# A change to a kernel

A Trainium2 kernel in Tile for eight cores. Each change is traced through the code before it is run; then its result is given, and at the end why.

## The inputs

From the reference program:

~~~python
kernel_name = 'mk_xattn_ffn_d1_seqx_r8_83caf0'
~~~

The reference program's inputs, by name, type and shape, before any split over the cores:

~~~text
x: bfloat16 [32, 64, 512]
ctx_4096: bfloat16 [32, 64, 512]
L0_xattn_Wq: bfloat16 [512, 64]
L0_xattn_Wk: bfloat16 [512, 64]
L0_xattn_Wv: bfloat16 [512, 64]
L0_xattn_Wo: bfloat16 [64, 512]
L0_xattn_bo: bfloat16 [64]
L0_xattn_g: bfloat16 [1, 64, 1]
L0_ffn_U_top: bfloat16 [512, 64]
L0_ffn_S_top: bfloat16 [64]
L0_ffn_Vh_top: bfloat16 [64, 512]
L0_ffn_U_tail: bfloat16 [512, 448]
L0_ffn_S_tail: bfloat16 [448]
L0_ffn_Vh_tail: bfloat16 [448, 512]
L0_ffn_U_tail_r: bfloat16 [512, 4]
L0_ffn_S_tail_r: bfloat16 [4]
L0_ffn_Vh_tail_r: bfloat16 [4, 512]
L0_ffn_alpha: bfloat16 [64]
L0_ffn_beta: bfloat16 [64]
L0_ffn_D: bfloat16 [4]
L0_ffn_R: bfloat16 [4, 4]
L0_ffn_bias: bfloat16 [512]
~~~

## The kernel

This version passes the check below.

~~~python
import concourse.bass as bass
import concourse.tile as tile
from concourse import mybir
from concourse.libnrt import PhysicalAddress
from concourse.replica_groups import get_dma_mask_from_physical, logical_to_physical_core_id
BF = mybir.dt.bfloat16
F32 = mybir.dt.float32
AF = mybir.ActivationFunctionType
ALU = mybir.AluOpType
AX = mybir.AxisListType
ET = mybir.EngineType
ALL = ("core_a", "core_b", "hbm")
def input_shard_spec():
    return {
        "x": (ALL, None, None),
        "ctx_4096": (ALL, None, None),
        "L0_ffn_U_top": (ALL, None),
        "L0_ffn_U_tail": (ALL, None),
        "L0_ffn_U_tail_r": (ALL, None),
    }
def kernel(tc: tile.TileContext, ins: dict, outs: list) -> None:
    nc = tc.nc
    out = outs[0]
    I = {k.replace("L0_xattn_", "").replace("L0_ffn_", ""): v for k, v in ins.items()}
    with (
        nc.allow_low_precision("bf16 intermediates"),
        nc.allow_non_contiguous_dma("small parameter vectors"),
        tc.tile_pool(name="per", bufs=1) as per,
        tc.tile_pool(name="wk", bufs=2) as wkp,
        tc.tile_pool(name="lg", bufs=2, space=bass.MemoryType.PSUM) as lgp,
        tc.tile_pool(name="acc", bufs=2, space=bass.MemoryType.PSUM) as accp,
        tc.tile_pool(name="atp", bufs=1, space=bass.MemoryType.PSUM) as atp,
        tc.tile_pool(name="smp", bufs=1, space=bass.MemoryType.PSUM) as smp,
        tc.manual_schedule(),
    ):
        def T(name, shape, dt=BF):
            return per.tile(shape, dt, name=name)
        def acc(dt=F32, n=512):
            return accp.tile([128, n], dt, name="acc" if dt == F32 else "accb", tag="acc")
        V_, S_, G_, A_, P_ = nc.vector, nc.sync, nc.gpsimd, nc.scalar, nc.tensor
        ctx = [T(f"ctx{P}", [128, 512]) for P in range(2)]
        xin = [T(f"xin{P}", [128, 512]) for P in range(2)]
        wk, wq, wv = (T(n, [128, 4, 64]) for n in ("wk", "wq", "wv"))
        wo = T("wo", [64, 512])
        V = T("V", [128, 4, 512])
        U = T("U", [64, 512])
        Vr = T("Vr", [4, 512])
        Rm = T("Rm", [4, 4])
        sS = T("sS", [128, 4])
        sab = T("sab", [64, 2])
        sr = T("sr", [4, 2])
        g_bc = T("g_bc", [128, 64])
        bo_r = T("bo_r", [1, 64])
        bias_bc = T("bias_bc", [128, 512])
        def pair(t, P):
            return t[2 * P:2 * P + 2, :, :].rearrange("b c n -> (b c) n")
        def rows(w):
            return w[:, :].rearrange("(j p) c -> p j c", p=128)
        ident = T("ident", [128, 128])
        sel2 = T("sel2", [128, 2])
        ones = T("ones", [128, 1])
        one_r = T("one_r", [1, 128])
        c512 = T("c512", [128, 128])
        mhalf = T("mhalf", [128, 8], F32)
        wobd = T("wobd", [128, 4, 2, 64])
        Gbd = T("Gbd", [128, 8, 128])
        warm = T("warm", [128, 512])
        UrT = T("UrT", [4, 64])
        sums = smp.tile([128, 512], F32, name="sums")
        V_.memset(warm[:], 0.0)
        V_.memset(ones[:], 1.0)
        V_.memset(one_r[:], 1.0)
        V_.memset(sel2[:], 0.0)
        V_.memset(sel2[0:64, 0:1], 1.0)
        V_.memset(sel2[64:128, 1:2], 1.0)
        V_.memset(mhalf[:], -0.5)
        V_.memset(c512[:], 1.0 / 512)
        V_.memset(wobd[:], 0.0)
        V_.memset(Gbd[:], 0.0)
        G_.memset(ident[:], 0.0)
        G_.affine_select(out=ident[:], in_=ident[:], compare_op=ALU.not_equal, fill=1.0, base=0, pattern=[[-1, 128]], channel_multiplier=1)
        S_.dma_start(out=wk[:], in_=rows(I["Wk"]))
        A_.dma_start(out=ctx[0][:], in_=pair(I["ctx_4096"], 0))
        S_.dma_start(out=xin[0][:], in_=pair(I["x"], 0))
        A_.dma_start(out=wq[:], in_=rows(I["Wq"]))
        S_.dma_start(out=xin[1][:], in_=pair(I["x"], 1))
        A_.dma_start(out=wo[:], in_=I["Wo"][:, :])
        S_.dma_start(out=wv[:], in_=rows(I["Wv"]))
        A_.dma_start(out=ctx[1][:], in_=pair(I["ctx_4096"], 1))
        G_.dma_start(out=sS[0:64, 0:1], in_=I["S_top"][:].unsqueeze(1))
        G_.dma_start(out=sab[:, 0:1], in_=I["alpha"][:].unsqueeze(1))
        G_.dma_start(out=sab[:, 1:2], in_=I["beta"][:].unsqueeze(1))
        G_.dma_start(out=sS[64:128, 0:1], in_=I["S_tail"][0:64].unsqueeze(1))
        G_.dma_start(out=sS[:, 1:4], in_=I["S_tail"][64:448].rearrange("(j p) -> p j", p=128))
        S_.dma_start(out=U[:, 0:64], in_=I["U_top"][:, :])
        S_.dma_start(out=U[:, 64:512], in_=I["U_tail"][:, :])
        S_.dma_start(out=V[:, 1:4, :], in_=I["Vh_tail"][64:448, :].rearrange("(j p) n -> p j n", p=128))
        S_.dma_start(out=V[0:64, 0, :], in_=I["Vh_top"][:, :])
        S_.dma_start(out=V[64:128, 0, :], in_=I["Vh_tail"][0:64, :])
        S_.dma_start(out=sr[:, 0:1], in_=I["S_tail_r"][:].unsqueeze(1))
        S_.dma_start(out=sr[:, 1:2], in_=I["D"][:].unsqueeze(1))
        S_.dma_start(out=Rm[:], in_=I["R"][:, :])
        S_.dma_start(out=UrT[:], in_=I["U_tail_r"][:, :].rearrange("o r -> r o"))
        S_.dma_start(out=Vr[:], in_=I["Vh_tail_r"][:, :])
        S_.dma_start(out=bo_r[:], in_=I["bo"][:].unsqueeze(0))
        S_.dma_start(out=g_bc[:], in_=I["g"][0, :, 0].partition_broadcast(128))
        S_.dma_start(out=bias_bc[:], in_=I["bias"][:].partition_broadcast(128))
        xn = [T(f"xn{P}", [128, 512]) for P in range(2)]
        xc = [T(f"xc{P}", [128, 512]) for P in range(2)]
        xb = [T(f"xb{P}", [128, 512]) for P in range(2)]
        mv = T("mv", [128, 2, 2], F32)
        vpe = T("vpe", [128, 2], F32)
        rstd1 = T("rstd1", [128, 2], F32)
        def ln1_stats(P):
            st = wkp.tile([128, 6], F32, name="st")
            V_.bn_stats(out=st[:], in_=xin[P][:])
            V_.bn_aggr(out=mv[:, P, :], in_=st[:])
            V_.tensor_scalar(vpe[:, P:P + 1], mv[:, P, 1:2], 1e-5, None, op0=ALU.add)
            G_.tensor_tensor(rstd1[:, P:P + 1], vpe[:, P:P + 1], mhalf[:, 0:1], op=ALU.pow)
        def ln1_apply(P):
            V_.tensor_scalar(xn[P][:], xin[P][:], mv[:, P, 0:1], rstd1[:, P:P + 1], op0=ALU.subtract, op1=ALU.mult)
        def x_side(P):
            G_.tensor_scalar(xc[P][:], xin[P][:], mv[:, P, 0:1], None, op0=ALU.subtract)
            G_.tensor_tensor(xb[P][:], xin[P][:], bias_bc[:], op=ALU.add)
        def transpose_dup(w, name):
            ps = acc(BF)
            for j in range(4):
                for d in range(2):
                    P_.transpose(ps[64 * d:64 * d + 64, j * 128:(j + 1) * 128], w[:, j, :], ident[:])
            t = T(name, [128, 512])
            V_.tensor_copy(t[:], ps[:])
            return t
        def transpose4(src, name):
            ps = acc(BF)
            for c in range(4):
                P_.transpose(ps[:, c * 128:(c + 1) * 128], src[:, c * 128:(c + 1) * 128], ident[:])
            t = T(name, [128, 512])
            V_.tensor_copy(t[:], ps[:])
            return t
        lgt = {}
        et = {}
        def logits(tile_id):
            kind, P, i = tile_id
            ps = lgp.tile([128, 2, 512], F32, name="lg", tag="lg")
            for b in range(2):
                r = slice(64 * b, 64 * b + 64)
                if kind == "k":
                    P_.matmul(ps[:, b, :], lhsT=ctx[P][r, i * 128:(i + 1) * 128], rhs=wkT[r, :], start=True, stop=True)
                else:
                    P_.matmul(ps[:, b, :], lhsT=wqT[r, i * 128:(i + 1) * 128], rhs=xn[P][r, :], start=True, stop=True)
            lgt[tile_id] = ps
        def expo(tile_id):
            kind, P, i = tile_id
            t = T(f"e{kind}{P}{i}", [128, 2, 512])
            A_.activation(t[:], lgt[tile_id][:], AF.Exp)
            et[tile_id] = t
        aps = [None, None]
        AT = [None, None]
        MT = [None, None]
        kinv = T("kinv", [128, 2, 8], F32)
        Rall = T("Rall", [128, 2, 4, 16])
        pn = [[None] * 4 for _ in range(2)]
        def k_acc(P, c):
            if c == 0:
                aps[P] = atp.tile([128, 512], F32, name="aps")
            for b in range(2):
                P_.matmul(aps[P][64 * b:64 * b + 64, :], lhsT=ctxT[P][:, c * 128 + 64 * b:c * 128 + 64 * b + 64], rhs=et["k", P, c][:, b, :], start=(c == 0), stop=(c == 3))
        def k_evict(P):
            t = T(f"AT{P}", [128, 512])
            A_.copy(t[:], aps[P][:])
            AT[P] = t
        def k_sum(P, c):
            sps = sums[:, 128 + 8 * P:136 + 8 * P]
            for j in range(4):
                for b in range(2):
                    P_.matmul(sps[:, j * 2 + b:j * 2 + b + 1], lhsT=et["k", P, c][:, b, j * 128:(j + 1) * 128], rhs=ones[:], start=False, stop=(c == 3), skip_group_check=True)
            if c == 3:
                V_.reciprocal(kinv[:, P, :], sps[:, 0:8])
        def make_MT(P):
            mps = acc()
            for h in range(8):
                pr = slice(64 * (h % 2), 64 * (h % 2) + 64)
                P_.matmul(mps[pr, (h // 2) * 128:(h // 2) * 128 + 128], lhsT=AT[P][:, h * 64:(h + 1) * 64], rhs=Gbd[:, h, :], start=True, stop=True)
            t = T(f"MT{P}", [128, 4, 2, 64])
            V_.tensor_tensor(t[:].rearrange("p j b o -> p (j b) o"), mps[:].rearrange("p (k o) -> p k o", o=64), kinv[:, P, :].unsqueeze(2).broadcast_to([128, 8, 64]), op=ALU.mult)
            MT[P] = t
        def q_sum(P, j):
            sps = sums[:, (P * 4 + j) * 16:(P * 4 + j) * 16 + 16]
            for b in range(2):
                for c in range(4):
                    k = (b * 4 + c) * 2
                    P_.matmul(sps[:, k:k + 2], lhsT=et["q", P, j][:, b, c * 128:(c + 1) * 128], rhs=sel2[:], start=False, stop=True, skip_group_check=True)
            V_.reciprocal(Rall[:, P, j, :], sps[:, 0:16])
        def q_norm(P, j):
            bps = accp.tile([128, 2, 512], BF, name="bps", tag="acc")
            for b in range(2):
                for c in range(4):
                    for hp in range(2):
                        k = (b * 4 + c) * 2 + hp
                        P_.transpose(bps[64 * hp:64 * hp + 64, b, c * 128:(c + 1) * 128], Rall[:, P, j, k:k + 1].broadcast_to([128, 64]), ident[:])
            t = T(f"p{P}{j}", [128, 2, 512])
            V_.tensor_tensor(t[:], et["q", P, j][:], bps[:], op=ALU.mult)
            pn[P][j] = t
        fps_ = [None, None]
        def final(P, js):
            if fps_[P] is None:
                fps_[P] = acc() if P == 0 else lgp.tile([128, 2, 512], F32, name="lg", tag="lg")[:, 0, :]
                P_.matmul(fps_[P][:], lhsT=one_r[:], rhs=bo_r[:].unsqueeze(1).broadcast_to([1, 8, 64]), start=True, stop=False, skip_group_check=True)
            for j in js:
                for c in range(4):
                    for b in range(2):
                        k = c * 128 + b * 64
                        P_.matmul(fps_[P][:, k:k + 64], lhsT=pn[P][j][:, b, c * 128:(c + 1) * 128], rhs=MT[P][:, j, b, :], start=False, stop=(j == 3 and c == 3 and b == 1), skip_group_check=True)
        def k3(t):
            return t.rearrange("p (k o) -> p k o", o=64)
        x2_, at_, sq2_ = [None, None], [None, None], [None, None]
        rn_, og_, rs_, xa_, z_, ab_ = {}, {}, {}, {}, {}, {}
        def t1(P, act_sqrt):
            fps = fps_[P]
            sq = wkp.tile([128, 512], BF, name="sq")
            A_.activation(sq[:], fps[:], AF.Square)
            og = wkp.tile([128, 512], BF, name="og")
            V_.tensor_tensor(k3(og[:]), k3(fps[:]), g_bc[:].unsqueeze(1).broadcast_to([128, 8, 64]), op=ALU.mult)
            ss = wkp.tile([128, 8], F32, name="ss")
            V_.tensor_reduce(ss[:], k3(sq[:]), axis=AX.X, op=ALU.add)
            V_.tensor_scalar(ss[:], ss[:], 1e-24, 1.0 / 64, op0=ALU.max, op1=ALU.mult)
            rn = wkp.tile([128, 8], F32, name="rn")
            if act_sqrt:
                sr_ = wkp.tile([128, 8], F32, name="srt")
                A_.activation(sr_[:], ss[:], AF.Sqrt)
                V_.reciprocal(rn[:], sr_[:])
            else:
                G_.tensor_tensor(rn[:], ss[:], mhalf[:], op=ALU.pow)
            rn_[P], og_[P] = rn, og
        def t2(P):
            at = wkp.tile([128, 512], BF, name="at")
            V_.tensor_tensor(k3(at[:]), k3(og_[P][:]), rn_[P][:].unsqueeze(2).broadcast_to([128, 8, 64]), op=ALU.mult)
            x2 = wkp.tile([128, 512], BF, name="x2")
            V_.tensor_tensor(x2[:], at[:], xT[P][:], op=ALU.add)
            sq2 = wkp.tile([128, 512], BF, name="sq2")
            x2_[P], at_[P], sq2_[P] = x2, at, sq2
        def t3(P):
            x2, at, sq2 = x2_[P], at_[P], sq2_[P]
            A_.activation(sq2[:], x2[:], AF.Square)
            if P == 0:
                zps, abps = atp.tile([128, 512], F32, name="aps"), acc(BF)
            else:
                zps = lgp.tile([128, 2, 512], F32, name="lg", tag="lg")[:, 0, :]
                abps = acc(BF)
            sps = sums[:, 144 + 2 * P:146 + 2 * P]
            for c in range(4):
                cs = slice(c * 128, (c + 1) * 128)
                P_.matmul(zps[:], lhsT=x2[:, cs], rhs=wall[:, :, c * 64:(c + 1) * 64], start=(c == 0), stop=(c == 3))
            for src, k in ((x2, 0), (sq2, 1)):
                for c in range(4):
                    cs = slice(c * 128, (c + 1) * 128)
                    P_.matmul(sps[:, k:k + 1], lhsT=src[:, cs], rhs=ones[:], start=False, stop=(c == 3), skip_group_check=True)
            for c in range(4):
                cs = slice(c * 128, (c + 1) * 128)
                P_.transpose(abps[:, cs], at[:, cs], ident[:])
            z_[P], ab_[P] = zps, abps
        def t4(P, act_sqrt):
            sps = sums[:, 144 + 2 * P:146 + 2 * P]
            ms = wkp.tile([128, 2], F32, name="ms")
            V_.tensor_scalar(ms[:], sps[:, 0:2], 1.0 / 512, None, op0=ALU.mult)
            nv = wkp.tile([128, 1], F32, name="nv")
            V_.scalar_tensor_tensor(nv[:], ms[:, 0:1], ms[:, 0:1], ms[:, 1:2], op0=ALU.mult, op1=ALU.subtract)
            rs = wkp.tile([128, 1], F32, name="rs")
            vv = wkp.tile([128, 1], F32, name="vv")
            nw = wkp.tile([128, 1], F32, name="nw")
            V_.tensor_scalar(nw[:], nv[:], 0.0, -1e-5, op0=ALU.min, op1=ALU.add)
            if act_sqrt:
                A_.activation(vv[:], nw[:], AF.Sqrt, scale=-1.0)
            else:
                G_.tensor_scalar(vv[:], nw[:], -1.0, None, op0=ALU.mult)
                G_.tensor_tensor(rs[:], vv[:], mhalf[:, 0:1], op=ALU.pow)
            xa = wkp.tile([128, 512], BF, name="xa")
            V_.tensor_tensor(xa[:], ab_[P][:], xb[P][:], op=ALU.add)
            if act_sqrt:
                V_.reciprocal(rs[:], vv[:])
            rs_[P], xa_[P] = rs, xa
        def t5(P):
            V_.scalar_tensor_tensor(y[P][:], z_[P][:], rs_[P][:], xa_[P][:], op0=ALU.mult, op1=ALU.add)
        def make_G1():
            wops = acc(BF)
            for j in range(4):
                P_.transpose(wops[:, j * 64:(j + 1) * 64], wo[:, j * 128:(j + 1) * 128], ident[0:64, 0:64])
            for h in range(2):
                pr = slice(64 * h, 64 * h + 64)
                V_.tensor_scalar(wobd[pr, :, h, :], wops[pr, 0:256].rearrange("p (j o) -> p j o", o=64), 0.125, None, op0=ALU.mult)
        def make_G2():
            gps = acc()
            for j in range(4):
                for d in range(2):
                    P_.matmul(gps[64 * d:64 * d + 64, j * 128:(j + 1) * 128], lhsT=wv[:, j, :], rhs=wobd[:, j, :, :].rearrange("p a o -> p (a o)"), start=True, stop=True)
            Gs = T("Gs", [128, 8, 64])
            V_.tensor_copy(Gs[:], gps[:].rearrange("p (h o) -> p h o", o=64))
            for b in range(2):
                pr = slice(64 * b, 64 * b + 64)
                G_.tensor_copy(Gbd[pr, :, 64 * b:64 * b + 64], Gs[pr, :, :])
        W = {}
        def weff_s():
            s1 = T("s1", [128, 4], F32)
            G_.tensor_copy(s1[:], sS[:])
            tmp = T("tmp", [64, 1], F32)
            G_.tensor_tensor(tmp[:], sS[0:64, 0:1], sab[:, 0:1], op=ALU.mult)
            G_.tensor_tensor(tmp[:], tmp[:], sab[:, 1:2], op=ALU.add)
            G_.tensor_scalar(s1[0:64, 0:1], tmp[:], 0.0, None, op0=ALU.max)
            W["s1"] = s1
        def weff_s2():
            BdT = T("BdT", [4, 64])
            srr = T("srr", [4, 1], F32)
            G_.tensor_scalar(srr[:], sr[:, 1:2], 0.0, None, op0=ALU.max)
            G_.tensor_tensor(srr[:], srr[:], sr[:, 0:1], op=ALU.mult)
            G_.tensor_scalar(BdT[:], UrT[:], srr[:], None, op0=ALU.mult)
            W["BdT"] = BdT
        def weff_1():
            s1 = W["s1"]
            ups = acc(BF)
            for j in range(4):
                P_.transpose(ups[:, j * 64:(j + 1) * 64], U[:, j * 128:(j + 1) * 128], ident[0:64, 0:64])
            UT = T("UT", [128, 4, 64])
            V_.tensor_tensor(UT[:], ups[:, 0:256].rearrange("p (j o) -> p j o", o=64), s1[:].unsqueeze(2).broadcast_to([128, 4, 64]), op=ALU.mult)
            W["UT"] = UT
        def weff_2a():
            BdT = W["BdT"]
            P_.matmul(sums[0:4, 256:320], lhsT=Rm[:], rhs=BdT[:], start=False, stop=True, skip_group_check=True)
            BRT = T("BRT", [4, 64])
            V_.tensor_copy(BRT[:], sums[0:4, 256:320])
            W["BRT"] = BRT
        def weff_2(its):
            UT, BRT = W["UT"], W["BRT"]
            if 0 in its:
                W["wps"] = acc()
            wps = W["wps"]
            for it in its:
                for j in (1, 2, 3, 0):
                    P_.matmul(wps[:, it * 64:(it + 1) * 64], lhsT=V[:, j, it * 128:(it + 1) * 128], rhs=UT[:, j, :], start=(j == 1), stop=False)
                P_.matmul(wps[:, it * 64:(it + 1) * 64], lhsT=Vr[:, it * 128:(it + 1) * 128], rhs=BRT[:], start=False, stop=True)
            if 3 not in its:
                return
            wsb = T("wsb", [128, 4, 64])
            V_.tensor_copy(wsb[:].rearrange("p a o -> p (a o)"), wps[:, 0:256])
            W["wsb"] = wsb
        def weff_3():
            wsb = W["wsb"]
            cmps = sums[:, 192:256]
            for it in range(4):
                P_.matmul(cmps[:, 0:64], lhsT=c512[:], rhs=wsb[:, it, :], start=False, stop=(it == 3), skip_group_check=True)
            V_.tensor_tensor(wc[:].rearrange("p (a o) -> p a o", o=64), wsb[:], cmps[:, 0:64].unsqueeze(1).broadcast_to([128, 4, 64]), op=ALU.subtract)
        wc = T("wc", [128, 256])
        wall = T("wall", [128, 8, 256])
        recv = T("recv", [128, 7, 2, 512])
        y = [T(f"y{P}", [128, 512]) for P in range(2)]
        ov = out[:, :, :].rearrange("(r q b) c n -> (b c) r q n", q=2, b=2)
        groups = [list(range(8))]
        with tc.collective(replica_groups=groups, shared_outs=[wall[:], recv[:]], sems=3) as cc:
            def gather_w():
                inc = cc.remote_dma_broadcast_einops(wall[:], wc[:], remote_sem=cc.sems[0], repeat="R p f -> S p R f")
                cc.wait_inc(cc.sems[0], inc, acquire=[wall[:]])
            def send(P):
                for arm in tc.SwitchCoreId([ET.Pool, ET.SP], n=128):
                    rank = arm.logical % 8
                    base = arm.logical - rank
                    tgt = PhysicalAddress.from_phys(logical_to_physical_core_id(base, 0))
                    if rank != 0:
                        mask = get_dma_mask_from_physical(arm.pa.phys, tgt.phys)
                        cc.remote_dma(recv[:, rank - 1, P, :], y[P][:], remote_sem=cc.sems[1 + P], pid=tgt.pnc, routing_id=tgt.rid, dma_engine_mask=mask)
                    else:
                        tot = 0
                        for r in range(1, 8):
                            src = logical_to_physical_core_id(base + r, 0)
                            tot += bin(get_dma_mask_from_physical(src, tgt.phys)).count("1")
                        nc.sync.dma_start(out=ov[:, 0, P, :], in_=y[P][:])
                        cc.wait_inc(cc.sems[1 + P], tot, acquire=[recv[:, :, P, :]])
                        nc.sync.dma_start(out=ov[:, 1:8, P, :], in_=recv[:, :, P, :])
            def setT(lst, P, src, name):
                return lambda: lst.__setitem__(P, transpose4(src[P], name))
            def keep_warm(n, w=512):
                t = lgp.tile([128, 2, 512], F32, name="lg", tag="lg")
                for _ in range(n):
                    P_.matmul(t[:, 0, 0:w], lhsT=warm[:, 0:128], rhs=warm[:, 0:w], start=True, stop=True)
            keep_warm(4)
            P_.matmul(sums[:, 511:512], lhsT=warm[:, 0:128], rhs=ones[:], start=True, stop=True, skip_group_check=True)
            ctxT = [None, None]
            xT = [None, None]
            order = [("k", 0, 0), ("k", 0, 1), ("q", 0, 0), ("k", 0, 2), ("q", 0, 1), ("k", 0, 3), ("q", 0, 2), ("k", 1, 0),
                     ("q", 0, 3), ("k", 1, 1), ("q", 1, 0), ("k", 1, 2), ("q", 1, 1), ("k", 1, 3), ("q", 1, 2), ("q", 1, 3)]
            wkT = transpose_dup(wk, "wkT")
            ln1_stats(0)
            ctxT[0] = transpose4(ctx[0], "ctxT0")
            logits(order[0])
            wqT = transpose_dup(wq, "wqT")
            logits(order[1])
            ln1_apply(0)
            weff_s()
            ex = {
                0: [lambda: ln1_stats(1)],
                1: [setT(ctxT, 1, ctx, "ctxT1"), make_G1, lambda: ln1_apply(1)],
                2: [make_G2, weff_s2],
                4: [weff_1, weff_2a],
                6: [lambda: weff_2([0, 1])],
                7: [lambda: weff_2([2, 3]), lambda: k_evict(0)],
                8: [lambda: make_MT(0), weff_3, gather_w, lambda: x_side(0)],
                10: [setT(xT, 0, xc, "xT0"), lambda: final(0, [0, 1]), lambda: x_side(1)],
                11: [lambda: final(0, [2, 3])],
                12: [lambda: t1(0, False), setT(xT, 1, xc, "xT1")],
                14: [lambda: k_evict(1), lambda: t2(0), lambda: make_MT(1)],
            }
            for i, t in enumerate(order):
                expo(t)
                if i + 2 < len(order):
                    logits(order[i + 2])
                if t[0] == "k":
                    k_acc(*t[1:])
                else:
                    q_sum(*t[1:])
                if i and order[i - 1][0] == "q":
                    q_norm(*order[i - 1][1:])
                if t[0] == "k":
                    k_sum(*t[1:])
                for f in ex.get(i, []):
                    f()
            dummy = T("dummy", [128, 1], F32)
            A_.activation(dummy[:], ones[:], AF.Sqrt)
            final(1, [0, 1, 2])
            q_norm(1, 3)
            final(1, [3])
            t3(0)
            t1(1, True)
            t4(0, False)
            t5(0)
            send(0)
            keep_warm(4)
            t2(1)
            t3(1)
            t4(1, True)
            t5(1)
            send(1)
~~~

## The check

Each version is built for the chip and then run in the instruction-level simulator with its race detector on. The run must end, and the outputs must be finite and agree with the reference within bounds. A version can fail by a data race, a semaphore race, a deadlock, NaN or inf, wrong values, a read of memory that it has not written, or a refusal by the build. The simulator fills memory that was never written with NaN and refuses most reads of bytes that still belong to an earlier tile. Tile gives a tile its slot at its first write; tiles of one tag take their slots in the order in which the code first writes them, while other ready work may be reordered; a deadlock over slots is found when the kernel is built.

## Change 1, to the kernel above

~~~diff
--- before.py
+++ after.py
@@ -119,8 +119,9 @@
             G_.tensor_tensor(rstd1[:, P:P + 1], vpe[:, P:P + 1], mhalf[:, 0:1], op=ALU.pow)
         def ln1_apply(P):
             V_.tensor_scalar(xn[P][:], xin[P][:], mv[:, P, 0:1], rstd1[:, P:P + 1], op0=ALU.subtract, op1=ALU.mult)
-        def x_side(P):
+        def x_c(P):
             G_.tensor_scalar(xc[P][:], xin[P][:], mv[:, P, 0:1], None, op0=ALU.subtract)
+        def x_b(P):
             G_.tensor_tensor(xb[P][:], xin[P][:], bias_bc[:], op=ALU.add)
         def transpose_dup(w, name):
             ps = acc(BF)
@@ -141,13 +142,19 @@
         et = {}
         def logits(tile_id):
             kind, P, i = tile_id
-            ps = lgp.tile([128, 2, 512], F32, name="lg", tag="lg")
-            for b in range(2):
-                r = slice(64 * b, 64 * b + 64)
-                if kind == "k":
+            if kind == "k":
+                ps = lgp.tile([128, 2, 512], F32, name="lg", tag="lg")
+                for b in range(2):
+                    r = slice(64 * b, 64 * b + 64)
                     P_.matmul(ps[:, b, :], lhsT=ctx[P][r, i * 128:(i + 1) * 128], rhs=wkT[r, :], start=True, stop=True)
-                else:
-                    P_.matmul(ps[:, b, :], lhsT=wqT[r, i * 128:(i + 1) * 128], rhs=xn[P][r, :], start=True, stop=True)
+            else:
+                hf, jp = divmod(i, 2)
+                ps = lgp.tile([128, 2, 512], F32, name="lg", tag="lg")
+                for jj in range(2):
+                    for b in range(2):
+                        r = slice(64 * b, 64 * b + 64)
+                        j = jp * 2 + jj
+                        P_.matmul(ps[:, b, jj * 256:(jj + 1) * 256], lhsT=wqT[r, j * 128:(j + 1) * 128], rhs=xn[P][r, hf * 256:(hf + 1) * 256], start=True, stop=True)
             lgt[tile_id] = ps
         def expo(tile_id):
             kind, P, i = tile_id
@@ -184,81 +191,98 @@
             t = T(f"MT{P}", [128, 4, 2, 64])
             V_.tensor_tensor(t[:].rearrange("p j b o -> p (j b) o"), mps[:].rearrange("p (k o) -> p k o", o=64), kinv[:, P, :].unsqueeze(2).broadcast_to([128, 8, 64]), op=ALU.mult)
             MT[P] = t
-        def q_sum(P, j):
-            sps = sums[:, (P * 4 + j) * 16:(P * 4 + j) * 16 + 16]
-            for b in range(2):
-                for c in range(4):
-                    k = (b * 4 + c) * 2
-                    P_.matmul(sps[:, k:k + 2], lhsT=et["q", P, j][:, b, c * 128:(c + 1) * 128], rhs=sel2[:], start=False, stop=True, skip_group_check=True)
-            V_.reciprocal(Rall[:, P, j, :], sps[:, 0:16])
-        def q_norm(P, j):
+        def q_sum(P, i):
+            sps = sums[:, (P * 4 + i) * 16:(P * 4 + i) * 16 + 16]
+            e = et["q", P, i]
+            for m in range(8):
+                P_.matmul(sps[:, 2 * m:2 * m + 2], lhsT=e[:, m // 4, (m % 4) * 128:(m % 4 + 1) * 128], rhs=sel2[:], start=False, stop=True, skip_group_check=True)
+            V_.reciprocal(Rall[:, P, i, :], sps[:, 0:16])
+        def q_norm(P, i):
             bps = accp.tile([128, 2, 512], BF, name="bps", tag="acc")
-            for b in range(2):
-                for c in range(4):
-                    for hp in range(2):
-                        k = (b * 4 + c) * 2 + hp
-                        P_.transpose(bps[64 * hp:64 * hp + 64, b, c * 128:(c + 1) * 128], Rall[:, P, j, k:k + 1].broadcast_to([128, 64]), ident[:])
-            t = T(f"p{P}{j}", [128, 2, 512])
-            V_.tensor_tensor(t[:], et["q", P, j][:], bps[:], op=ALU.mult)
-            pn[P][j] = t
-        fps_ = [None, None]
-        def final(P, js):
-            if fps_[P] is None:
-                fps_[P] = acc() if P == 0 else lgp.tile([128, 2, 512], F32, name="lg", tag="lg")[:, 0, :]
-                P_.matmul(fps_[P][:], lhsT=one_r[:], rhs=bo_r[:].unsqueeze(1).broadcast_to([1, 8, 64]), start=True, stop=False, skip_group_check=True)
-            for j in js:
-                for c in range(4):
-                    for b in range(2):
-                        k = c * 128 + b * 64
-                        P_.matmul(fps_[P][:, k:k + 64], lhsT=pn[P][j][:, b, c * 128:(c + 1) * 128], rhs=MT[P][:, j, b, :], start=False, stop=(j == 3 and c == 3 and b == 1), skip_group_check=True)
+            for m in range(8):
+                for hp in range(2):
+                    k = 2 * m + hp
+                    P_.transpose(bps[64 * hp:64 * hp + 64, m // 4, (m % 4) * 128:(m % 4 + 1) * 128], Rall[:, P, i, k:k + 1].broadcast_to([128, 64]), ident[:])
+            t = T(f"p{P}{i}", [128, 2, 512])
+            V_.tensor_tensor(t[:], et["q", P, i][:], bps[:], op=ALU.mult)
+            pn[P][i] = t
+        fps_ = {}
+        def final(P, hf, jps):
+            if (P, hf) not in fps_:
+                if P == 0:
+                    fps_[P, hf] = acc(n=256)
+                else:
+                    if hf == 0:
+                        fps_["lg"] = lgp.tile([128, 2, 512], F32, name="lg", tag="lg")
+                    fps_[P, hf] = fps_["lg"][:, hf, 0:256]
+                P_.matmul(fps_[P, hf][:], lhsT=one_r[:], rhs=bo_r[:].unsqueeze(1).broadcast_to([1, 4, 64]), start=True, stop=False, skip_group_check=True)
+            f = fps_[P, hf]
+            for jp in jps:
+                t = pn[P][hf * 2 + jp]
+                for jj in range(2):
+                    for c in range(2):
+                        for b in range(2):
+                            k = c * 128 + b * 64
+                            P_.matmul(f[:, k:k + 64], lhsT=t[:, b, (jj * 2 + c) * 128:(jj * 2 + c + 1) * 128], rhs=MT[P][:, jp * 2 + jj, b, :], start=False, stop=(jp == 1 and jj == 1 and c == 1 and b == 1), skip_group_check=True)
         def k3(t):
             return t.rearrange("p (k o) -> p k o", o=64)
-        x2_, at_, sq2_ = [None, None], [None, None], [None, None]
         rn_, og_, rs_, xa_, z_, ab_ = {}, {}, {}, {}, {}, {}
-        def t1(P, act_sqrt):
-            fps = fps_[P]
-            sq = wkp.tile([128, 512], BF, name="sq")
-            A_.activation(sq[:], fps[:], AF.Square)
-            og = wkp.tile([128, 512], BF, name="og")
-            V_.tensor_tensor(k3(og[:]), k3(fps[:]), g_bc[:].unsqueeze(1).broadcast_to([128, 8, 64]), op=ALU.mult)
-            ss = wkp.tile([128, 8], F32, name="ss")
-            V_.tensor_reduce(ss[:], k3(sq[:]), axis=AX.X, op=ALU.add)
+        ss_ = {}
+        x2_ = [T(f"x2{P}", [128, 512]) for P in range(2)]
+        at_ = [T(f"at{P}", [128, 512]) for P in range(2)]
+        sq2_ = [T(f"sq2{P}", [128, 512]) for P in range(2)]
+        def half(hf):
+            return slice(hf * 256, (hf + 1) * 256)
+        def t1a(P, hf):
+            sq = wkp.tile([128, 256], BF, name="sq")
+            A_.activation(sq[:], fps_[P, hf][:], AF.Square)
+            ss_[P, hf] = sq
+        def t1b(P, hf):
+            og = wkp.tile([128, 256], BF, name="og")
+            V_.tensor_tensor(k3(og[:]), k3(fps_[P, hf][:]), g_bc[:].unsqueeze(1).broadcast_to([128, 4, 64]), op=ALU.mult)
+            og_[P, hf] = og
+        def t1c(P, hf, act_sqrt):
+            ss = wkp.tile([128, 4], F32, name="ss")
+            V_.tensor_reduce(ss[:], k3(ss_[P, hf][:]), axis=AX.X, op=ALU.add)
             V_.tensor_scalar(ss[:], ss[:], 1e-24, 1.0 / 64, op0=ALU.max, op1=ALU.mult)
-            rn = wkp.tile([128, 8], F32, name="rn")
+            rn = wkp.tile([128, 4], F32, name="rn")
             if act_sqrt:
-                sr_ = wkp.tile([128, 8], F32, name="srt")
+                sr_ = wkp.tile([128, 4], F32, name="srt")
                 A_.activation(sr_[:], ss[:], AF.Sqrt)
+                rn_[P, hf] = (rn, sr_)
+            else:
+                G_.tensor_tensor(rn[:], ss[:], mhalf[:, 0:4], op=ALU.pow)
+                rn_[P, hf] = (rn, None)
+        def t2(P, hf):
+            rn, sr_ = rn_[P, hf]
+            if sr_ is not None:
                 V_.reciprocal(rn[:], sr_[:])
-            else:
-                G_.tensor_tensor(rn[:], ss[:], mhalf[:], op=ALU.pow)
-            rn_[P], og_[P] = rn, og
-        def t2(P):
-            at = wkp.tile([128, 512], BF, name="at")
-            V_.tensor_tensor(k3(at[:]), k3(og_[P][:]), rn_[P][:].unsqueeze(2).broadcast_to([128, 8, 64]), op=ALU.mult)
-            x2 = wkp.tile([128, 512], BF, name="x2")
-            V_.tensor_tensor(x2[:], at[:], xT[P][:], op=ALU.add)
-            sq2 = wkp.tile([128, 512], BF, name="sq2")
-            x2_[P], at_[P], sq2_[P] = x2, at, sq2
-        def t3(P):
+            h = half(hf)
+            V_.tensor_tensor(k3(at_[P][:, h]), k3(og_[P, hf][:]), rn[:].unsqueeze(2).broadcast_to([128, 4, 64]), op=ALU.mult)
+            V_.tensor_tensor(x2_[P][:, h], at_[P][:, h], xT[P][:, h], op=ALU.add)
+        def t3(P, hf):
             x2, at, sq2 = x2_[P], at_[P], sq2_[P]
-            A_.activation(sq2[:], x2[:], AF.Square)
-            if P == 0:
-                zps, abps = atp.tile([128, 512], F32, name="aps"), acc(BF)
-            else:
-                zps = lgp.tile([128, 2, 512], F32, name="lg", tag="lg")[:, 0, :]
-                abps = acc(BF)
+            h = half(hf)
+            A_.activation(sq2[:, h], x2[:, h], AF.Square)
+            if hf == 0:
+                if P == 0:
+                    z_[P], ab_[P] = atp.tile([128, 512], F32, name="aps"), None
+                else:
+                    lgz = lgp.tile([128, 2, 512], F32, name="lg", tag="lg")
+                    z_[P], ab_[P] = lgz[:, 0, :], acc(BF)
+            if hf == 1 and P == 0:
+                ab_[P] = acc(BF)
+            zps, abps = z_[P], ab_[P]
             sps = sums[:, 144 + 2 * P:146 + 2 * P]
-            for c in range(4):
-                cs = slice(c * 128, (c + 1) * 128)
-                P_.matmul(zps[:], lhsT=x2[:, cs], rhs=wall[:, :, c * 64:(c + 1) * 64], start=(c == 0), stop=(c == 3))
+            cs_ = [slice(c * 128, (c + 1) * 128) for c in range(4)]
+            my = (0, 1) if hf == 0 else (2, 3)
+            for c in my:
+                P_.matmul(zps[:], lhsT=x2[:, cs_[c]], rhs=wall[:, :, c * 64:(c + 1) * 64], start=(c == 0), stop=(c == 3), skip_group_check=True)
             for src, k in ((x2, 0), (sq2, 1)):
-                for c in range(4):
-                    cs = slice(c * 128, (c + 1) * 128)
-                    P_.matmul(sps[:, k:k + 1], lhsT=src[:, cs], rhs=ones[:], start=False, stop=(c == 3), skip_group_check=True)
-            for c in range(4):
-                cs = slice(c * 128, (c + 1) * 128)
-                P_.transpose(abps[:, cs], at[:, cs], ident[:])
-            z_[P], ab_[P] = zps, abps
+                for c in my:
+                    P_.matmul(sps[:, k:k + 1], lhsT=src[:, cs_[c]], rhs=ones[:], start=False, stop=(c == 3), skip_group_check=True)
+            for c in (my if P == 1 else ((), range(4))[hf]):
+                P_.transpose(abps[:, cs_[c]], at[:, cs_[c]], ident[:])
         def t4(P, act_sqrt):
             sps = sums[:, 144 + 2 * P:146 + 2 * P]
             ms = wkp.tile([128, 2], F32, name="ms")
@@ -354,7 +378,7 @@
         y = [T(f"y{P}", [128, 512]) for P in range(2)]
         ov = out[:, :, :].rearrange("(r q b) c n -> (b c) r q n", q=2, b=2)
         groups = [list(range(8))]
-        with tc.collective(replica_groups=groups, shared_outs=[wall[:], recv[:]], sems=3) as cc:
+        with tc.collective(replica_groups=groups, shared_outs=[wall[:], recv[:]], sems=9) as cc:
             def gather_w():
                 inc = cc.remote_dma_broadcast_einops(wall[:], wc[:], remote_sem=cc.sems[0], repeat="R p f -> S p R f")
                 cc.wait_inc(cc.sems[0], inc, acquire=[wall[:]])
@@ -363,17 +387,22 @@
                     rank = arm.logical % 8
                     base = arm.logical - rank
                     tgt = PhysicalAddress.from_phys(logical_to_physical_core_id(base, 0))
+                    def sem(r):
+                        return cc.sems[1] if P == 0 else cc.sems[1 + r]
+                    def mask(r):
+                        return get_dma_mask_from_physical(logical_to_physical_core_id(base + r, 0), tgt.phys)
                     if rank != 0:
-                        mask = get_dma_mask_from_physical(arm.pa.phys, tgt.phys)
-                        cc.remote_dma(recv[:, rank - 1, P, :], y[P][:], remote_sem=cc.sems[1 + P], pid=tgt.pnc, routing_id=tgt.rid, dma_engine_mask=mask)
+                        cc.remote_dma(recv[:, rank - 1, P, :], y[P][:], remote_sem=sem(rank), pid=tgt.pnc, routing_id=tgt.rid, dma_engine_mask=mask(rank))
                     else:
-                        tot = 0
-                        for r in range(1, 8):
-                            src = logical_to_physical_core_id(base + r, 0)
-                            tot += bin(get_dma_mask_from_physical(src, tgt.phys)).count("1")
                         nc.sync.dma_start(out=ov[:, 0, P, :], in_=y[P][:])
-                        cc.wait_inc(cc.sems[1 + P], tot, acquire=[recv[:, :, P, :]])
-                        nc.sync.dma_start(out=ov[:, 1:8, P, :], in_=recv[:, :, P, :])
+                        cnt = {r: bin(mask(r)).count("1") for r in range(1, 8)}
+                        if P == 0:
+                            cc.wait_inc(sem(1), sum(cnt.values()), acquire=[recv[:, :, P, :]])
+                            nc.sync.dma_start(out=ov[:, 1:8, P, :], in_=recv[:, :, P, :])
+                        else:
+                            for r in (1, 2, 4, 3, 5, 6, 7):
+                                cc.wait_inc(sem(r), cnt[r], acquire=[recv[:, r - 1, P, :]])
+                                nc.sync.dma_start(out=ov[:, r, P, :], in_=recv[:, r - 1, P, :])
             def setT(lst, P, src, name):
                 return lambda: lst.__setitem__(P, transpose4(src[P], name))
             def keep_warm(n, w=512):
@@ -385,7 +414,7 @@
             ctxT = [None, None]
             xT = [None, None]
             order = [("k", 0, 0), ("k", 0, 1), ("q", 0, 0), ("k", 0, 2), ("q", 0, 1), ("k", 0, 3), ("q", 0, 2), ("k", 1, 0),
-                     ("q", 0, 3), ("k", 1, 1), ("q", 1, 0), ("k", 1, 2), ("q", 1, 1), ("k", 1, 3), ("q", 1, 2), ("q", 1, 3)]
+                     ("q", 0, 3), ("k", 1, 1), ("k", 1, 2), ("q", 1, 0), ("k", 1, 3), ("q", 1, 1), ("q", 1, 2), ("q", 1, 3)]
             wkT = transpose_dup(wk, "wkT")
             ln1_stats(0)
             ctxT[0] = transpose4(ctx[0], "ctxT0")
@@ -397,43 +426,55 @@
             ex = {
                 0: [lambda: ln1_stats(1)],
                 1: [setT(ctxT, 1, ctx, "ctxT1"), make_G1, lambda: ln1_apply(1)],
-                2: [make_G2, weff_s2],
+                2: [weff_s2],
+                3: [make_G2, lambda: x_c(0)],
                 4: [weff_1, weff_2a],
-                6: [lambda: weff_2([0, 1])],
-                7: [lambda: weff_2([2, 3]), lambda: k_evict(0)],
-                8: [lambda: make_MT(0), weff_3, gather_w, lambda: x_side(0)],
-                10: [setT(xT, 0, xc, "xT0"), lambda: final(0, [0, 1]), lambda: x_side(1)],
-                11: [lambda: final(0, [2, 3])],
-                12: [lambda: t1(0, False), setT(xT, 1, xc, "xT1")],
-                14: [lambda: k_evict(1), lambda: t2(0), lambda: make_MT(1)],
+                5: [lambda: x_c(1)],
+                6: [lambda: k_evict(0), lambda: weff_2([0, 1]), lambda: x_b(0)],
+                7: [lambda: make_MT(0), lambda: weff_2([2, 3])],
+                8: [lambda: final(0, 0, [0, 1]), weff_3, gather_w, setT(xT, 0, xc, "xT0"), lambda: t1b(0, 0)],
+                9: [lambda: t1a(0, 0), lambda: t1c(0, 0, False)],
+                10: [setT(xT, 1, xc, "xT1"), lambda: x_b(1)],
+                11: [lambda: final(0, 1, [0, 1]), lambda: t2(0, 0), lambda: t1b(0, 1)],
+                12: [lambda: t1a(0, 1), lambda: t1c(0, 1, False)],
+                13: [lambda: t3(0, 0)],
+                14: [lambda: k_evict(1), lambda: make_MT(1), lambda: t2(0, 1)],
+                15: [lambda: t3(0, 1), lambda: final(1, 0, [0, 1]), lambda: t1b(1, 0), lambda: t1a(1, 0)],
             }
+            pend = []
             for i, t in enumerate(order):
                 expo(t)
                 if i + 2 < len(order):
                     logits(order[i + 2])
                 if t[0] == "k":
                     k_acc(*t[1:])
+                    pend.append(t[1:])
                 else:
                     q_sum(*t[1:])
+                    for z in pend:
+                        k_sum(*z)
+                    pend = []
                 if i and order[i - 1][0] == "q":
                     q_norm(*order[i - 1][1:])
-                if t[0] == "k":
-                    k_sum(*t[1:])
                 for f in ex.get(i, []):
                     f()
             dummy = T("dummy", [128, 1], F32)
             A_.activation(dummy[:], ones[:], AF.Sqrt)
-            final(1, [0, 1, 2])
+            final(1, 1, [0])
             q_norm(1, 3)
-            final(1, [3])
-            t3(0)
-            t1(1, True)
+            t1c(1, 0, True)
             t4(0, False)
+            final(1, 1, [1])
+            t1a(1, 1)
+            t1b(1, 1)
+            t2(1, 0)
+            t1c(1, 1, True)
+            t3(1, 0)
             t5(0)
             send(0)
-            keep_warm(4)
-            t2(1)
-            t3(1)
+            keep_warm(3)
+            t2(1, 1)
+            t3(1, 1)
             t4(1, True)
             t5(1)
             send(1)
~~~

### Trace

1. The diff in order.
 - `x_side` splits into `x_c` (writes `xc`) and `x_b` (writes `xb`), both on Pool.
 - q `logits` writes two 256-column pieces per `b` in an `lg` tile, for token half `hf` and two `j`.
 - `q_sum`/`q_norm` use a flat `m`; `final` works per (P, hf), with `acc(n=256)` for P=0 and the two banks of one `lg` tile for P=1.
 - `t1` becomes `t1a/b/c`, and `t2`/`t3` work by half; `x2`, `at`, `sq2` move to `per`.
 - `sems` goes from 3 to 9; P=1 uses one semaphore per sender.
 - `order`, `ex`, the `pend` list and the tail are rescheduled.

2. `x_c`/`x_b`. Is anything read early? `x_c(0)` is at trip 3 and xT0 at 8; `x_c(1)` at 5 and xT1 at 10. `x_b(0)` is at 6 and `x_b(1)` at 10; `t4` reads both after the loop. Each write comes first.

3. q logits indices. i=0: hf=0, jp=0, j=0,1, tokens 0:256. i=1: j=2,3, the same tokens. i=3: hf=1, j=2,3, tokens 256:512. For each `b`, columns 0:256 then 256:512 of bank `b` are filled. The second `start=True` clears the bank's bits. Does that harm the first piece? The Trainium skill's PSUM page says only bits are cleared and not data, and each piece is a single matmul, so the first result stays. Row tile 0 writes only bank 0 and row tile 64 only bank 1, so no two row tiles meet in a bank.

4. Sums and normalising. For m=5: b=1, block 1, columns 10:12 of the 16; `q_norm` uses k=10,11 and writes `bps[64*hp.., 1, 128:256]`. The numbering agrees. `sums` columns are 0–127 for q, 128–143 for k, 144–147 for t3, 192–319 for weights: disjoint. All start=False after the one start=True matmul at column 511, so first writes overwrite and later ones add.

5. `pend`. Trips 0 and 1 append k(0,0), k(0,1), flushed at 2; trip 5's k(0,3) is flushed at 6, writing `kinv[:,0]`, before `make_MT(0)` at 7. Trips 9 and 10 flush at 11; trip 12's k(1,3) flushes at 13, before `make_MT(1)` at 14. Every c is summed once, and c=3 last.

6. `final`. hf=0 needs pn[0] and pn[1], normalised at trips 3 and 5, and is called at 8. hf=1 needs pn[2] (7) and pn[3] (9), called at 11. For P=1, pn[0] comes at 12, pn[1] at 14, pn[2] at 15; `final(1,0,..)` is in ex 15, `final(1,1,[0])` follows, and `q_norm(1,3)` precedes `final(1,1,[1])`. Column `k = c*128 + b*64` in a half equals the former global column minus 256*hf; `MT[P][:, jp*2+jj, b, :]` matches the j of that block. The bias matmul opens each bank alone: [128,2,512] fp32 gives hf its own 2 KiB bank.

7. `acc` slots, two of them. At trip 6 `weff_2([0,1])` opens `wps`, which lives until the copy in `weff_2([2,3])`. At trip 7 `q_norm(0,2)` opens `bps`, then `make_MT(0)` opens `mps`, before that copy. Does `mps` wait for `wps`, whose remaining matmuls come later on TensorE? Slots come from the free pool, and `bps` is freed by `V_.tensor_tensor(t[:], ...)` of `q_norm`, which needs only earlier transposes. So `mps` takes that slot. A strictly rotating allocator would make a cycle here; a free list does not.

8. Later `acc` tiles. Trip 8: fps(0,0), xT0 (freed by its copy). Trip 9: `bps` of (0,3); fps(0,0) ends at `t1a(0,0)`. Trip 11: fps(0,1), then `bps` at 12, `t1a(0,1)` at 12. Trip 15: `bps`, then `abps` for P=0, held to `t4(0)`; `q_norm(1,3)` takes the other slot. `t3(1,0)` opens the P=1 `abps` after `t4(0)`. At most one tile is long-lived each time.

9. `atp`, one slot. `t3(0,0)` at trip 13 writes `z` into the slot of `aps[1]`, yet `k_evict(1)` is coded at 14. Does TensorE block for ever? ScalarE before that eviction has expo(13), the sq2 Square, and expo(14). logits(14) was issued at trip 12, logits(13) at 11; the Square needs x2 from `t2(0,0)` at 11. k_acc(1,3) ran at 12. None needs TensorE work behind the z matmul, so the copy runs, the slot frees, and z proceeds. z's halves are c=0,1 then c=2,3, with nothing else in that bank.

10. `lg` slots. The `final(1,0)` tile waits for expo(14); `lgz` in `t3(1,0)` waits for expo(15). `keep_warm(3)` then needs the fps tile free: `t1a(1,1)` and `t1b(1,1)` precede. `lgz` stays live to `t5(1)` in the other slot.

11. Work tiles. `og` (1,0) at 15 follows `t2(0,1)` at 14; then (1,0) and (1,1) fill two slots until their `t2`. For P=1, `rn` is first written in `t2`, from `srt`. `at`, `x2`, `sq2` take 6 KiB in `per`, as much as left `wkp`. `at_[0]` is transposed only at hf=1, with both halves written. VectorE reads one PSUM tensor per instruction: fps with `g_bc`, `abps` with `xb`.

12. PSUM collisions. `t1a` (ScalarE) and `t1b` (VectorE) read the same bank; does anything order them? Same-bank pairs of two engines within a tensor are serialized by the bank tracker. The halves of P=1 are in different banks.

13. z needs `wall` at trip 13; each core sends `wc` at trip 8, before it can block on `wall`, so no cross-core cycle over `wall`. `weff_3` has `wsb` from 7; `make_G2` at 3 precedes Gbd's use at 7; `BdT` at 2 precedes `weff_2a` at 4.

14. Semaphores. P=0 uses sems[1] with the sum of seven popcounts. P=1 uses 1+r, so 2 to 8, inside nine; one sender each, wait `cnt[r]`. Can another sender meet that wait? No, indices differ. Each output copy reads just the acquired `recv[:, r-1, P, :]`, and r covers 1–7 once. The sender's mask comes from the same (source, target) pair as the count.

15. The forecast is a clean run. The riskiest new access is `mps` at trip 7 with `wps` still open, closed by the release of `bps` after `q_norm`'s multiply; next is z on `aps[1]`'s slot, closed by `k_evict(1)` being free to run on ScalarE.

Verdict before the run: it passes the check (chance of passing: 80 in 100).

### Result

The version passed the check.

## Why change 1 passed

A near version deadlocked:

~~~text
concourse.bass_interp.DeadlockException: Deadlock detected!
Tile bps_874 (needed by I-875, InstMatmult from kernel.py::205) is waiting for a slot of tag 'acc' of pool 'acc' (bufs=2); all of that tag's slots are held by acc_864, accb_747.
If the tiles on a line above must be live at the same time, raise bufs= for their tag or give some of them another tag.
Core 0, ins I-876, InstMatmult from kernel.py::205 deadlocked waiting for instruction I-875, InstMatmult from kernel.py::205 to start in instruction I-876
Core 0, ins I-877, InstMatmult from kernel.py::205 deadlocked waiting for instruction I-875, InstMatmult from kernel.py::205 to start in instruction I-877
[cut]
~~~

From that version to this one:

~~~diff
--- before.py
+++ after.py
@@ -210,5 +210,10 @@
         def final(P, hf, jps):
             if (P, hf) not in fps_:
-                fps_[P, hf] = acc(n=256)
+                if P == 0:
+                    fps_[P, hf] = acc(n=256)
+                else:
+                    if hf == 0:
+                        fps_["lg"] = lgp.tile([128, 2, 512], F32, name="lg", tag="lg")
+                    fps_[P, hf] = fps_["lg"][:, hf, 0:256]
                 P_.matmul(fps_[P, hf][:], lhsT=one_r[:], rhs=bo_r[:].unsqueeze(1).broadcast_to([1, 4, 64]), start=True, stop=False, skip_group_check=True)
             f = fps_[P, hf]
@@ -262,8 +267,10 @@
             if hf == 0:
                 if P == 0:
-                    z_[P], ab_[P] = atp.tile([128, 512], F32, name="aps"), acc(BF)
+                    z_[P], ab_[P] = atp.tile([128, 512], F32, name="aps"), None
                 else:
                     lgz = lgp.tile([128, 2, 512], F32, name="lg", tag="lg")
                     z_[P], ab_[P] = lgz[:, 0, :], acc(BF)
+            if hf == 1 and P == 0:
+                ab_[P] = acc(BF)
             zps, abps = z_[P], ab_[P]
             sps = sums[:, 144 + 2 * P:146 + 2 * P]
@@ -275,5 +282,5 @@
                 for c in my:
                     P_.matmul(sps[:, k:k + 1], lhsT=src[:, cs_[c]], rhs=ones[:], start=False, stop=(c == 3), skip_group_check=True)
-            for c in my:
+            for c in (my if P == 1 else ((), range(4))[hf]):
                 P_.transpose(abps[:, cs_[c]], at[:, cs_[c]], ident[:])
         def t4(P, act_sqrt):
~~~

The tightest place is `q_norm(1, 3)` in the tail, coded between `final(1, 1, [0])` and `final(1, 1, [1])`. Its `bps` needs one of two `acc` slots while the P=0 `abps` holds the other until `t4(0, False)`. The slot is free because the P=1 accumulators live in `lgp`: `fps_[P, hf] = fps_["lg"][:, hf, 0:256]`.

The near version used `acc(n=256)` for P=1 too. Its message has `bps_874` waiting with `acc_864` and `accb_747` holding both slots. After `acc_864`, `final(1, 1, [0])` issues one bias matmul and eight products, ids 865 to 873, which matches `bps_874`. So `acc_864` is fps(1,1), since no other fp32 `acc()` tile is followed by nine instructions and then a `bps`. `accb_747` is the P=0 `abps`, the only bf16 `acc()` tile still unread there.

fps(1,1) cannot finish before `pn[1][3]`, which `q_norm(1, 3)` makes. The `abps` is read by the `xa` add of `t4(0, False)`, coded on VectorE after that multiply. Neither slot comes free.

Rule, from the message: tiles of a tag that must live together need that many slots. Opening `abps` only at `hf == 1` shortens its hold, but it still spans `q_norm(1, 3)`; the `lg` placement decides. Either edit alone was not run.

On a chip. No chip run of this version is shown, and a pass in the simulator leaves that open.

The trace in hindsight. Step 8 decided it with "`q_norm(1,3)` takes the other slot", resting on step 6, which puts both P=1 halves in the banks of one `lg` tile. 

Step 8's list leaves out `xT1` at trip 10 and, at trip 14, the `bps` of (1,1) and `mps`, each freed by its own copy or multiply. Step 15 ranks trip 7 first, whereas the near run shows the tail as the tightest place. Step 7's remark on "a strictly rotating allocator" is a hypothetical that no run shown tests; its free-slot reading fits the pass and the message's wording about held slots. The pass settles, for this build, the doubts over `mps` beside `wps` and over z taking the slot of `aps[1]`.

To carry over. When an accumulation is split around the step that produces its last operand, count every tile of its tag still open at that step, including one whose reader is coded later, and check that a slot remains for the step's own tile.
